# A change to a kernel

A Trainium2 kernel in raw Bass. Each change is traced through the code before it is run; then its result is given, and at the end why.

## The inputs

From the reference program:

~~~python
kernel_name = 'mk_gps_d1_gnn_r8_4ab911'
~~~

The reference program's inputs, by name, type and shape:

~~~text
x: float32 [1250, 1024]
src: int32 [20000]
dst: int32 [20000]
L0_gnn_W: float32 [1024, 1024]
L0_gnn_a: float32 [1, 2048]
L0_mix_proj_mat: float32 [64, 128]
L0_mix_wq: float32 [1024, 1024]
L0_mix_bq: float32 [1024]
L0_mix_wk: float32 [1024, 1024]
L0_mix_bk: float32 [1024]
L0_mix_wv: float32 [1024, 1024]
L0_mix_bv: float32 [1024]
L0_mix_wo: float32 [1024, 1024]
L0_mix_bo: float32 [1024]
L0_mix_ln1_g: float32 [1024]
L0_mix_ln1_b: float32 [1024]
L0_mix_w1: float32 [1024, 512]
L0_mix_b1: float32 [512]
L0_mix_w2: float32 [512, 1024]
L0_mix_b2: float32 [1024]
L0_mix_ln2_g: float32 [1024]
L0_mix_ln2_b: float32 [1024]
L0_ffn_w_gate: float32 [512, 1024]
L0_ffn_w_up: float32 [512, 1024]
L0_ffn_w_down: float32 [1024, 512]
~~~

## The kernel

This version passes the check below. Parts that the changes do not touch are left out, as marked.

~~~python
from contextlib import ExitStack
import concourse.bass as bass
import numpy as np
from concourse import mybir
ALU = mybir.AluOpType
ACT = mybir.ActivationFunctionType
AX = mybir.AxisListType
F32 = mybir.dt.float32
F32R = mybir.dt.float32r
BF16 = mybir.dt.bfloat16
FP16 = mybir.dt.float16
I32 = mybir.dt.int32
U16 = mybir.dt.uint16
N, D = 1250, 1024
E = 20000
T = 125
# ... lines 17 to 22 stand in the diff
HOT = 3
FF = 512
HEADS, DH, KMAP = 16, 64, 128
PAIRS = HEADS // 2
LN_EPS = 1e-5
GNN_EPS = 1e-5
SLOPE = 0.1
FLT_MAX = 3.4028234e38
# ... lines 31 to 34 left out
H_EXT = D + 2
H_COLS = H_EXT // 3
def f32(ap):
    return ap.bitcast(F32)
SIZES = {F32: 4, F32R: 4, I32: 4, BF16: 2, FP16: 2, U16: 2}
class Place:
    def __init__(self, nc, base, size):
        self.nc, self.at, self.end = nc, base, base + size
    def put(self, name, shape, dt):
        tensor = self.nc.alloc_sbuf_tensor_at(name, shape, dt, offset=self.at)
        self.at += (int(np.prod(shape[1:])) * SIZES[dt] + 31) // 32 * 32
        assert self.at <= self.end, name
        return tensor
class Core:
    def __init__(self, nc, stack, inputs, out):
        self.nc, self.stack, self.inp, self.out = nc, stack, inputs, out
        self.sems = []
        self.waits_passed = nc.alloc_semaphore(name="waits_passed")
        self.x_in = self.keep("x_in", [T, 2, D], F32)
        self.x_loaded = [nc.alloc_semaphore(name=f"x_loaded{i}") for i in range(2)]
        self.x_base = 0
        self.x_tiles = inputs["x"].rearrange("(i p) n -> i p n", p=T)
    def move(self, queue, out, rows_in, sem):
        queue.dma_start(out[0:T16], rows_in[0:T16]).then_inc(sem, 16)
        queue.dma_start(out[T16:T], rows_in[T16:T]).then_inc(sem, 16)
    def load_x(self, sp, i, slot):
        self.move(sp, self.x_in[:, slot, :], self.x_tiles[bass.ds(i, 1)].rearrange("a p n -> p (a n)"), self.x_loaded[slot])
    def wait_x(self, engine, i, slot):
        engine.wait_ge(self.x_loaded[slot], self.x_base + MOVED + MOVED // 2 * (i - slot))
# ... lines 64 to 77 left out
    def wo_lo(self, dve, k):
        hi, lo = self.wo_parts(k)
# ... lines 80 to 89 left out
    def sem(self, name):
        self.sems.append(self.nc.alloc_semaphore(name=name))
        return self.sems[-1]
# ... lines 93 to 96 left out
    def keep(self, name, shape, dt):
        return self.stack.enter_context(self.nc.sbuf_tensor(name, shape, dt))
def spread(vector, rows):
    return vector.rearrange("(a n) -> a n", a=1).to_broadcast([rows, vector.shape[0]])
def count_and_second_norm(core):
    nc, inp = core.nc, core.inp
    x2_hi, x2_lo = core.x2_hi, core.x2_lo
    with ExitStack() as ctx:
        over_hi, over_first_lo, over_lo, over_keys = core.late_hi(), core.early_lo(), core.late_lo(), core.keys_place()
        def ps(name, shape):
            return ctx.enter_context(nc.psum_tensor(name, shape, F32))
# ... lines 108 to 123 left out
        junk = over_lo.put("junk", [T, D], BF16)
# ... lines 125 to 158 left out
        s_z = core.sem("z4_ready")
# ... lines 160 to 234 left out
        def _(act):
            def first_stats(i):
# ... lines 237 to 243 left out
                act.activation(junk[:], xr[i][:], ACT.Square, bias=core.negmean[:, col],
                               accum_out=core.var[:, col]).then_inc(s_stat, 1)
# ... lines 246 to 256 left out
            def affine(i):
                if i >= 2:
                    act.wait_ge(s_lo, i - 1)
                for k in range(K8):
# ... lines 261 to 264 left out
                    last = act.activation(x2[:, i % 2, k, :], p_t[:, k // 4, (k % 4) * T:(k % 4 + 1) * T], ACT.Identity,
                                          scale=g, bias=b)
# ... lines 267 to 288 left out
        def _(dve):
# ... lines 290 to 326 left out
            def keep_lo(i):
                dve.wait_ge(s_hi, i + 1)
                cols = slice(i * T, (i + 1) * T)
                dve.tensor_tensor(x2_lo[:, :, cols], x2[:, i % 2], f32(x2_hi[:, :, cols]), ALU.subtract).then_inc(s_lo, 1)
            with dve.register("chunks_done") as done, dve.register("first_chunk") as r0, dve.register("past_chunk") as r1:
                dve.reg_mov(done, 0)
                def tile_onehots(t):
                    first, past = groups_of(dve, t, (r0, r1))
                    with dve.Fori(first, past, HOT) as g:
                        before = dve.snap(done, min_val=0, max_val=NT * (CHUNKS + HOT))
                        for j in range(HOT):
                            dve.wait_ge(s_used, before + j + 1)
                            at = bass.ds(g + j, 1)
# ... lines 340 to 358 left out
        def _(pe):
            ident = core.ident
# ... lines 361 to 379 left out
            def transposes(i):
                pe.wait_ge(s_z, i + 1)
# ... lines 382 to 390 left out
            with pe.register("chunks_done") as done, pe.register("first_chunk") as r0, pe.register("past_chunk") as r1:
                pe.reg_mov(done, 0)
                def count_tile(t):
# ... lines 394 to 397 left out
                    first, past = groups_of(pe, t, (r0, r1))
# ... lines 399 to 406 left out
                    for n, (a, w) in enumerate(THIRDS):
# ... lines 408 to 411 left out
                pe.transpose(p_cols[:, 0:COLUMN_COUNT], core.vectors[:], ident[0:COLUMN_COUNT, 0:COLUMN_COUNT]).then_inc(s_vt, 1)
# ... lines 413 to 416 left out
def attend_over_edges(core):
    nc, inp = core.nc, core.inp
# ... lines 419 to 440 stand in the diff
        s_z = core.sem("scores_ready")
        s_y = core.sem("leaky_ready")
        s_e = core.sem("edge_exp_ready")
        s_a = core.sem("edge_weights_ready")
        s_ahi = core.sem("a_hi_ready")
        s_alo = core.sem("a_lo_ready")
# ... lines 447 to 450 left out
        s_hp = core.sem("above_zero_ready")
        s_elu = core.sem("elu_ready")
# ... lines 453 to 462 stand in the diff
        def _(sp):
            def load_counts(i):
                core.move(sp, counts[:, i % SLOTS], core.counts_dram[i], s_cnt[i % SLOTS])
# ... lines 466 to 472 stand in the diff
                core.load_wo(sp, k)
            sp.wait_ge(core.attention_stored, 16 * PAIRS)
            for p in range(2):
                core.load_attention(sp, p, p)
            for i in range(NT):
                if i + SLOTS < NT:
                    sp.wait_ge(s_a, parts_of(i))
                    load_counts(i + SLOTS)
                if i < NT - 1:
                    store(i)
# ... lines 483 to 493 stand in the diff
            def add_x(i):
                pool.wait_ge(s_elu, i + 1)
                pool.wait_ge(s_xb, i + 1)
                if i >= 2:
                    pool.wait_ge(s_st[i % 2], MOVED * (i // 2))
                pool.tensor_tensor(gnn[:, i % 2, :], high[:].rearrange("p a n -> p (a n)")[:, 0:D], x_in[:, i % 2, :],
                                   ALU.add).then_inc(s_gnn, 1)
            weights_lo(1)
            pool.wait_ge(s_b2, MOVED)
# ... lines 503 to 506 left out
                add_x(i)
            add_b2(NT - 1)
# ... lines 509 to 542 stand in the diff
                exps(i + 1)
                weights_hi(i + 1)
                if i >= 2:
# ... lines 546 to 548 left out
            elu_parts(NT - 2)
        @block.vector
        def _(dve):
# ... lines 552 to 577 stand in the diff
                dve.tensor_scalar(rsum[:, 0:1], p_o[0:T, i % 2, 2, D - 2 * H_COLS:D - 2 * H_COLS + 1], GNN_EPS, None,
                                  ALU.add).then_inc(s_rs, 1)
                dve.wait_ge(s_rs, 2 * i + 1)
                dve.reciprocal(rsum[:, 1:2], rsum[:, 0:1]).then_inc(s_rs, 1)
                dve.wait_ge(s_rs, 2 * i + 2)
                dve.tensor_scalar(low[:], p_o[0:T, i % 2, :, 0:H_COLS], rsum[:, 1:2], 0.0, ALU.mult, ALU.min).then_inc(s_m, 1)
            def elu_sum(i):
                dve.wait_ge(s_em, i + 1)
# ... lines 586 to 595 stand in the diff
                weights(i + 1)
                if i >= 2:
                    elu_parts(i - 2)
                    elu_sum(i - 2)
            core.attention_lo(dve, 0)
            core.wo_lo(dve, 0)
            elu_parts(NT - 2)
# ... lines 603 to 632 stand in the diff
COLUMNS = ["L0_mix_ln1_g", "L0_mix_ln1_b", "L0_mix_bk", "L0_mix_bv", "L0_mix_bq", "L0_mix_ln2_g", "L0_mix_ln2_b",
           "L0_mix_b1"]
COLUMN_AT = {name: slice(n * K8, n * K8 + (FF // 128 if name == "L0_mix_b1" else K8)) for n, name in enumerate(COLUMNS)}
COLUMN_COUNT = COLUMN_AT["L0_mix_b1"].stop
STEPS = 5
CHUNK = 2 * T
V_GROUPS = [(0, 3), (3, 3), (6, 4)]
def linear_attention_and_node_features(core):
    nc, inp = core.nc, core.inp
    x2_hi, x2_lo = core.x2_hi, core.x2_lo
    with ExitStack() as ctx:
        early_lo, late_hi, late_lo, keys = core.early_lo(), core.late_hi(), core.late_lo(), core.keys_place()
        w_in, w_hi, w_lo = core.mix_in, core.mix_hi, core.mix_lo
        h_hi, h_lo, gnn_w_hi, gnn_w_lo = core.h_hi, core.h_lo, core.w_hi, core.w_lo
# ... lines 647 to 657 left out
        whole = late_hi.put("whole_turns", [128, 2, 512], F32)
        part = late_hi.put("part_turn", [128, 2, 512], F32)
        away = whole
        cs = late_hi.put("cos_sin", [128, 2, 1024], F32)
        cs_hi = late_hi.put("cos_sin_hi", [128, 2, 1024], F32R)
        cs_lo = late_hi.put("cos_sin_lo", [128, 2, 1024], F32R)
        kv_t = late_lo.put("kv_t", [128, 4, 128], F32)
# ... lines 665 to 671 stand in the diff
        p_tr = banks[:, 3].rearrange("p (b t) -> p b t", b=4)
        PIECES = 12
        TERNARY_AT = {5: range(0, 3), 6: range(3, 6), 7: range(6, 9), 8: range(9, 12)}
        TURNS_AT = ((0, 1), (0, 6), (1, 3))
        LAST_PAIR = PAIRS - 1
        x_in = core.x_in
        over_values, over_keys, over_in, over_x2 = core.values_place(), core.keys_place(), core.in_place(), core.x2_rest()
# ... lines 679 to 697 stand in the diff
            return k if k < len(w_raw) else k - len(w_raw)
        def lows_done(engine, k):
            engine.wait_ge(s_gwlo, k + 1)
# ... lines 701 to 729 left out
        s_a = core.sem("a_loaded")
# ... lines 731 to 742 left out
        s_sc = core.sem("weight_scale_step")
        s_tern = core.sem("ternary_step")
# ... lines 745 to 751 stand in the diff
            rows = D * 128 // weight.shape[1]
            return weight[part * rows:(part + 1) * rows, :].rearrange("(a p) n -> p a n", p=128)
        def in_slot(n):
            return f_in[:, n % 2, :].rearrange("p (a n) -> p a n", a=1 if n % PIECES < 8 else 2)
        block = ctx.enter_context(nc.Block())
        def done(j, k):
            return 2 * STEPS * j + k + 1
        def slot_free(engine, sem, j, k):
            if isinstance(j, int) and j == 0 and k < 2:
                return
            engine.wait_ge(sem, 2 * STEPS * j + k - 1)
# ... lines 763 to 779 left out
        def _(sp):
# ... lines 781 to 783 left out
            for p in range(2):
                sp.wait_ge(core.counts_stored[p], MOVED * NT // 2)
                core.load_x(sp, p, p)
            def store(j):
                sp.wait_ge(s_atk, STEPS * j + STEPS)
                sp.dma_start(core.attn_dram[bass.ds(j * 128, 128), :], attn_t[:]).then_inc(s_st, 16)
# ... lines 790 to 794 left out
            def store_piece(n):
                sp.wait_ge(s_wk, n + 1)
                which, part = divmod(n, 4)
                sp.dma_start(core.ternary_dram[which][:, part * D:(part + 1) * D], turned[:, n % 2, :]).then_inc(s_tst[n % 2], 16)
            def load_w(k):
                sp.dma_start(w_raw[raw_slot(k)], inp["L0_gnn_W"][k * 128:(k + 1) * 128, :]).then_inc(s_gw[raw_slot(k)], 16)
            for k in range(3):
                sp.wait_ge(s_wlo[k], PAIRS)
# ... lines 803 to 813 left out
            core.move(sp, a_lr, inp["L0_gnn_a"].to_broadcast([T, 2 * D]), s_a)
            sp.wait_ge(s_xt, 3)
            core.load_x(sp, 4, 0)
            store(LAST_PAIR)
            for i in range(4, NT + 3):
# ... lines 819 to 828 stand in the diff
            pool.memset(half_pi[:], HALF_PI).then_inc(s_zero, 1)
            def split_lo(which, j):
                pool.wait_ge(s_whi[which], j + 1)
                pool.tensor_tensor(w_lo[which][:], w_in[which][:], f32(w_hi[which][:]), ALU.subtract).then_inc(s_wlo[which], 1)
            def keep_lo(j, k):
                pool.wait_ge(s_cshi, done(j, k))
                pool.tensor_tensor(full(cs_lo, k), full(cs, k), f32(full(cs_hi, k)), ALU.subtract).then_inc(s_cslo[0], 1)
            pool.wait_ge(s_proj, 32)
            pool.tensor_scalar(proj[:], proj[:], 1.0 / (DH ** 0.5 * 2 * 3.141592653589793), None, ALU.mult).then_inc(s_prep, 1)
# ... lines 838 to 840 left out
            pool.tensor_tensor(proj_lo[:], proj[:], f32(proj_hi[:]), ALU.subtract).then_inc(s_prep, 1)
            pool.wait_ge(s_prep, 3)
            for n, half in enumerate((proj_lo, proj_hi)):
                pool.tensor_tensor(proj_both[:, n], f32(half[:, 0]), f32(half[:, 1]), ALU.add).then_inc(s_prep, 1)
            def load_piece(n):
                pool.dma_start(in_slot(n), piece(n % PIECES)).then_inc(s_f[n % 2], 16)
# ... lines 847 to 866 left out
            pool.wait_ge(s_at, STEPS * PAIRS)
            pool.memset(f32(h_hi[:, :, D:D + 1]), 1.0).then_inc(s_ones, 1)
            pool.memset(f32(h_hi[:, :, D + 1:]), 0.0).then_inc(s_ones, 1)
            lows_done(pool, 7)
            pool.memset(f32(h_lo[:, :, D:]), 0.0).then_inc(s_ones, 1)
            pool.tensor_copy(core.ident_b[:], core.ident[:]).then_inc(s_ib, 1)
            for n in range(6, PIECES + 2):
                pool.wait_ge(s_mag, n - 1)
                load_piece(n)
                if n == 9:
                    pool.wait_ge(core.attention_stored, 16 * PAIRS)
# ... lines 878 to 883 left out
        def _(act):
# ... lines 885 to 950 left out
            def keep_turned(n):
                act.wait_ge(s_wt, n + 1)
                if n >= 2:
                    act.wait_ge(s_tst[n % 2], 16 * (n // 2))
                act.activation(turned[:, n % 2, :].rearrange("p (b t) -> p b t", b=8), p_wt[:], ACT.Copy).then_inc(s_wk, 1)
            def keep_xt_hi(i):
                act.wait_ge(s_xt, i + 1)
                if i >= 2:
                    act.wait_ge(s_h, i - 1)
                act.activation(xt_hi[i % 2][:].rearrange("p (a k) t -> p a (k t)", a=2), p_xt(i)[:, :, 0:4 * T],
                               ACT.Copy).then_inc(s_thi, 1)
# ... lines 962 to 1067 left out
            keep_xt_hi(3)
# ... lines 1069 to 1072 left out
            keep_xt_hi(4)
            normalise(5)
# ... lines 1075 to 1088 stand in the diff
                a, w = THIRDS[n]
                dve.wait_ge(s_kqhi, 6 * j + (3 if which == QUERY else 0) + n + 1)
                if which == QUERY:
                    for h in range(2):
                        head, other = slice(h * DH, (h + 1) * DH), slice((1 - h) * DH, (2 - h) * DH)
                        last = dve.scalar_tensor_tensor(q_both[other, h, a:a + w], p_w[head, n, 0:w], bias[which][head, bass.ds(j, 1)],
                                                        f32(q_both[head, h, a:a + w]), ALU.add, ALU.subtract)
                    last.then_inc(s_qlo, 1)
                else:
                    dve.scalar_tensor_tensor(k_lo[:, a:a + w], p_w[:, n, 0:w], bias[which][:, bass.ds(j, 1)], f32(k_hi[:, a:a + w]),
                                             ALU.add, ALU.subtract).then_inc(s_klo, 1)
            def keep_v(j, group):
                first, count = V_GROUPS[group]
                dve.wait_ge(s_trhi, 4 * j + group + 1)
                dve.tensor_tensor(v_both[:, first:first + count, :, 1], p_tr[0:T, 0:count, :].rearrange("p i (h d) -> p i h d", h=2),
                                  f32(v_both[:, first:first + count, :, 0]), ALU.subtract).then_inc(s_trlo, 1)
            def add_kv(j):
                dve.wait_ge(s_kvs, 2 * j + 1)
                dve.scalar_tensor_tensor(kv_sum[:], p_tr[:, :, 0:DH], 1.0 / KMAP, kv_sum[:], ALU.mult, ALU.add).then_inc(s_kvs, 1)
# ... lines 1108 to 1113 left out
            def add_attention(j, c):
                dve.wait_ge(s_atc, STEPS * j + c + 1)
                for h in range(2):
                    head, other = slice(h * DH, (h + 1) * DH), slice((1 - h) * DH, (2 - h) * DH)
                    here = attn_t[head, c * CHUNK:(c + 1) * CHUNK]
                    last = dve.tensor_tensor(here, here, p_at(c)[other, h * CHUNK:(h + 1) * CHUNK], ALU.add)
                last.then_inc(s_atk, 1)
            def phases(j, k):
                dve.wait_ge(s_p, done(j, k))
                slot_free(dve, s_cs, j, k)
                dve.tensor_scalar(flat(whole, k), flat(p_p, k), MAGIC, -MAGIC, ALU.add, ALU.add).then_inc(s_whole, 1)
                dve.wait_ge(s_whole, done(j, k))
                dve.tensor_tensor(flat(part, k), flat(p_p, k), flat(whole, k), ALU.subtract).then_inc(s_part, 1)
            def keep_lo(j, k):
                dve.wait_ge(s_cshi, done(j, k))
                dve.tensor_tensor(full(cs_lo, k), full(cs, k), f32(full(cs_hi, k)), ALU.subtract).then_inc(s_cslo[1], 1)
            def low_of_w(k):
                dve.wait_ge(s_gwhi, k + 1)
                dve.tensor_tensor(gnn_w_lo[:, k, :], w_raw[raw_slot(k)], f32(gnn_w_hi[:, k, :]), ALU.subtract).then_inc(s_gwlo, 1)
# ... lines 1133 to 1135 left out
            for which in (KEY, QUERY):
                dve.wait_ge(s_whi[which], 1)
                dve.tensor_tensor(w_lo[which][:], w_in[which][:], f32(w_hi[which][:]), ALU.subtract).then_inc(s_wlo[which], 1)
# ... lines 1139 to 1161 left out
            def ternary_piece(n):
                which = n // 4
                scale = w_scale[:, which:which + 1]
# ... lines 1165 to 1234 left out
            dve.wait_ge(s_a, MOVED)
# ... lines 1236 to 1238 left out
            keep_xt_lo(2)
            add_attention(j, 3)
# ... lines 1241 to 1247 stand in the diff
                if i == 5:
                    dve.wait_ge(s_tot, 1)
                    dve.tensor_reduce(w_scale[:], p_tot[:, 0:PIECES].rearrange("p (w q) -> p w q", w=3), AX.X, ALU.add).then_inc(s_sc, 1)
                    dve.wait_ge(s_sc, 1)
                    dve.tensor_scalar(core.w_mean[:], w_scale[:], 1.0 / (FF * D), 1e-5, ALU.mult, ALU.max).then_inc(s_sc, 1)
                    dve.wait_ge(s_sc, 2)
                    dve.reciprocal(w_scale[:], core.w_mean[:]).then_inc(s_sc, 1)
# ... lines 1255 to 1260 stand in the diff
                a, w = THIRDS[n]
                if first == 0:
                    pe.wait_ge(s_wlo[which], j + 1)
                for k in range(first, past):
                    for m, (left, right) in enumerate(((w_lo, x2_hi), (w_hi, x2_lo), (w_hi, x2_hi))):
                        last = pe.matmul(p_w[:, n, 0:w], left[which][:, k, :], right[:, k, a:a + w],
                                         start=(k == 0 and m == 0), stop=(k == K8 - 1 and m == 2))
                if past == K8:
                    last.then_inc(s_prod, 1)
            def value_run(j, n, first=0, past=K8):
                if first == 0:
                    pe.wait_ge(s_qlo, 3 * j - 2 + n)
                product(VALUE, j, n, first, past)
# ... lines 1274 to 1313 left out
            def accumulate_kv(j, k):
# ... lines 1315 to 1319 left out
                hi, lo = keys_view(cs_hi, k % 2), keys_view(cs_lo, k % 2)
# ... lines 1321 to 1382 left out
            def products(i):
                pe.wait_ge(s_tlo, i + 1)
                pe.wait_ge(s_hdone, i - 1)
                at = dict(zip(TURNS_AT, TERNARY_AT.get(i - 1, ())))
# ... lines 1387 to 1394 left out
            def turn(n):
# ... lines 1396 to 1399 left out
                for b in range(8):
                    at = b if n < 8 else b % 2 * 4 + b // 2
# ... lines 1402 to 1478 left out
            transposes(3)
            first_products(2, range(half, K8))
# ... lines 1481 to 1486 stand in the diff
    W1_PARTS = K8 // 2
    F4 = FF // 128
    g2, b2c = core.cols[:, COLUMN_AT["L0_mix_ln2_g"]], core.cols[:, COLUMN_AT["L0_mix_ln2_b"]]
    b1c = core.cols[:, COLUMN_AT["L0_mix_b1"]]
    with ExitStack() as ctx:
        def sb(name, shape, dt=F32):
            return ctx.enter_context(nc.sbuf_tensor(name, shape, dt))
        raw, at_in = core.raw, core.at_in
        w_rest = sb("wo_rest", [128, 2, K8 - 1, D], F32R)
        core.wo_parts = lambda k: (core.wo_first[:, 0], core.wo_first[:, 1]) if k == 0 else (w_rest[:, 0, k - 1], w_rest[:, 1, k - 1])
# ... lines 1497 to 1501 left out
        junk = sb("junk6", [T, D], BF16)
        small = sb("small6", [T, 4])
        rsum = sb("last_row_sum", [T, 2])
        p_o = [core.psum[:, 0:2], core.psum[:, 6:8]]
# ... lines 1506 to 1509 left out
        low = x1[:, 8:10].rearrange("p a n -> p (a n)")[:, 0:3 * H_COLS].rearrange("p (a n) -> p a n", a=3)
        high = x1[:, 6:8].rearrange("p a n -> p (a n)")[:, 0:3 * H_COLS].rearrange("p (a n) -> p a n", a=3)
        gnn = x1[:, 5]
# ... lines 1513 to 1521 left out
        s_alo = core.at_lo_ready
# ... lines 1523 to 1528 left out
        s_z = core.sem("first_z7_ready")
# ... lines 1530 to 1557 left out
        def _(act):
# ... lines 1559 to 1570 left out
            def stats(i):
# ... lines 1572 to 1575 left out
                act.activation(junk[:], x1[:, i, :], ACT.Square, bias=core.negmean[:, col],
                               accum_out=core.var[:, col]).then_inc(s_stat, 1)
# ... lines 1578 to 1616 left out
        def _(dve):
            def add(i):
# ... lines 1619 to 1624 left out
                dve.scalar_tensor_tensor(x1[:, i, :].rearrange("p (b n) -> p b n", b=2), p_o[i % 2][0:T], 1.0,
                                         xn[:, i % 2].rearrange("p (b n) -> p b n", b=2), ALU.mult, ALU.add,
                                         accum_out=core.mean[:, i:i + 1]).then_inc(s_x1, 1)
# ... lines 1628 to 1706 left out
        def sb(name, shape, dt=F32):
            return ctx.enter_context(nc.sbuf_tensor(name, shape, dt))
        def ps(name, shape, dt=F32):
# ... lines 1710 to 1731 left out
        junk = sb("junk7", [T, D], BF16)
# ... lines 1733 to 1749 left out
        s_z = core.sem("z7_ready")
# ... lines 1751 to 2192 left out
def gps_layer_kernel(nc, inputs, out):
    with ExitStack() as stack:
        core = Core(nc, stack, inputs, out)
        core.ident = core.keep("ident", [128, 128], F32)
        core.ident_ready = core.sem("ident_ready")
        core.mean = core.keep("row_sums", [T, NT], F32)
        core.negmean = core.keep("neg_means", [T, NT], F32)
        core.var = core.keep("variances", [T, NT], F32)
        core.root = core.keep("roots", [T, NT], F32)
        core.tmp = core.keep("first_rstd", [T, NT], F32)
        core.rstd = core.keep("rstd", [T, NT], F32)
        core.rstd2 = core.keep("rstd2", [T, NT], F32)
        core.ln_scale = core.keep("ln_scale", [T, NT], F32)
        core.ln_shift = core.keep("ln_shift", [T, NT], F32)
        core.xn_shift = core.keep("xn_shift", [T, NT], F32)
        core.gnn_dram = nc.dram_tensor("gnn_dram", (NT, T, D), F32).ap()
        core.counts_dram = nc.dram_tensor("counts_dram", (NT, T, NT, T), U16).ap()
        core.attn_dram = nc.dram_tensor("attn_dram", (D, N), F32).ap()
        core.ternary_dram = [nc.dram_tensor(f"ternary_dram{n}", (128, FF * D // 128), BF16).ap() for n in range(3)]
        core.ident_b = core.keep("ident_b", [128, 128], BF16)
        core.minus_half = core.keep("minus_half", [T, NT], F32)
        core.c1 = core.keep("hidden_bias", [128, FF // 128], F32)
        core.w_mean = core.keep("w_mean", [128, 3], F32)
        core.w_scale = core.keep("w_scale", [128, 3], F32)
        core.mag = core.keep("magnitude_sums", [128, 12], F32)
        core.al = core.keep("al", [T, NT], F32)
        core.ar = core.keep("ar", [T, NT], F32)
        core.vectors = core.keep("vectors", [COLUMN_COUNT, 128], F32)
        core.vectors_loaded = core.sem("vectors_loaded")
# ... lines 2222 to 2227 stand in the diff
        core.wo_hi_ready, core.wo_lo_ready, core.at_hi_ready, core.at_lo_ready, core.last_attended, core.first_transposed = (
            nc.alloc_semaphore(name=name) for name in ("wo_hi_ready", "wo_lo_ready", "at_hi_ready", "at_lo_ready",
                                                       "last_tile_attended", "first_z7_transposed"))
        core.mix_loaded, core.mix_hi_ready, core.mix_lo_ready = (
            [nc.alloc_semaphore(name=f"{what}_{n}") for n in "vkq"] for what in ("weights_loaded", "weights_hi", "weights_lo"))
        with ExitStack() as gnn:
            core.attn_t = gnn.enter_context(nc.sbuf_tensor("attn_t", [128, N], F32, side="right"))
            core.h_hi = gnn.enter_context(nc.sbuf_tensor("h_hi", [T, NT, H_EXT], F32R, side="right"))
            hi_at = nc.sbuf_top
            core.h_lo = gnn.enter_context(nc.sbuf_tensor("h_lo", [T, NT, H_EXT], F32R, side="right"))
            lo_at = nc.sbuf_top
            h_bytes, two_tiles, half_mix, keys_bytes = 4 * NT * H_EXT // 32 * 32, 8224, 2 * 4 * D, 2 * 5024
            x2_at = (nc.sbuf_base + 31) // 32 * 32
            with nc.sbuf_tensor("x2", [128, 2 * K8 * N], F32R) as x2:
# ... lines 2242 to 2247 stand in the diff
                    core.in_place = lambda: Place(nc, mixes_at + 2 * half_mix + keys_bytes, half_mix)
                    core.early_hi = lambda: Place(nc, hi_at, two_tiles)
                    core.late_hi = lambda: Place(nc, hi_at + two_tiles, h_bytes - two_tiles)
# ... lines 2251 to 2256 stand in the diff
                    lo_v, lo_k, hi_v, hi_k = (values.put(f"mix_{name}", shape, F32R) for name in ("lo_v", "lo_k", "hi_v", "hi_k"))
                    hi_q, lo_q = (first_h.put(f"mix_{name}", shape, F32R) for name in ("hi_q", "lo_q"))
# ... lines 2259 to 2268 stand in the diff
            core.wo_first = prefetch.enter_context(nc.sbuf_tensor("wo_first", [128, 2, D], F32R))
            core.at_hi = [prefetch.enter_context(nc.sbuf_tensor("at_hi0", [128, K8, T], F32R))]
# ... lines 2271 to 2277 stand in the diff
        core.w1_lo = stack.enter_context(nc.sbuf_tensor("w1_lo", [128, K8, FF], F32R, side="right"))
        project_attention(core)
# ... lines 2280 to 2301 left out
~~~

## The check

Each version is built for the chip and then run in the instruction-level simulator with its race detector on. The run must end, and the outputs must be finite and agree with the reference within bounds. A version can fail by a data race, a semaphore race, a deadlock, NaN or inf, wrong values, a read of memory that it has not written, or a refusal by the build. The simulator fills memory that was never written with NaN and refuses most reads of bytes that still belong to an earlier tile. The race detector takes semaphore waits and drains, with what follows from them, as order. Queue order serves between TensorE's matmuls and transposes, except in the row-tile case below; on another engine it does not order a compute instruction's write after an earlier compute instruction's read, whatever the distance. It also counts as data races, when nothing orders them, two engines on one PSUM bank and 32-partition quadrant, reads included; two matmuls from different row tiles of one tiling mode into one bank and quadrant; and two Pool instructions in which different Q7 cores both read or both write the same 16 partitions, the cores being counted from each operand's start partition. A wait on an engine's compute instruction covers its earlier compute instructions. Most reads of SBUF or PSUM bytes last written under another tensor's name are refused, padding included.

## Change 1, to the kernel above

~~~diff
--- before.py
+++ after.py
@@ -17,6 +17,8 @@
 NT = N // T
 T16 = T // 16 * 16
 MOVED = 32
+HALF_D = NT // 2
+HALF = HALF_D * T
 K8 = D // 128
 CHUNKS = E // T
 EDGE_ROWS = CHUNKS // 2
@@ -419,22 +421,35 @@
     h_hi, h_lo = core.h_hi, core.h_lo
     SLOTS = 3
     with ExitStack() as ctx:
-        def sb(name, shape, dt=F32):
-            return ctx.enter_context(nc.sbuf_tensor(name, shape, dt))
+        place = Place(nc, core.attend_at, core.last_piece_at - core.attend_at)
+        b2 = place.put("b2", [T, D], F32)
         al_all = core.attn_t[0:T]
-        counts = sb("counts", [T, SLOTS, NT, T], U16)
-        z = sb("z", [T, 2, NT, T])
-        a_hi = sb("a_hi", [T, 2, NT, T], F32R)
-        a_lo = sb("a_lo", [T, 2, NT, T], F32R)
+        counts = core.counts
+        odd = [place.put(name, [T, NT, T], dt) for name, dt in (("z1", F32), ("a_hi1", F32R), ("a_lo1", F32R))]
         x_in = core.x_in
-        low = sb("low", [T, 3, H_COLS])
-        high = sb("high", [T, 3, H_COLS])
-        gnn = sb("gnn", [T, 2, D])
-        rsum = sb("rsum", [T, 2])
-        b2 = sb("b2", [T, D])
-        warm = sb("exp_table_warm", [T, 1])
+        low = place.put("low", [T, 3, H_COLS], F32)
+        high = place.put("high", [T, 3, H_COLS], F32)
+        gnn = core.keys_place().put("gnn", [T, 2, D], F32)
+        rsum = place.put("rsum", [T, 2], F32)
         p_o = core.psum[:, 0:6].rearrange("p (a b) n -> p a b n", a=2)
-        p_al0 = core.psum[:, 6, 0:T]
+        last_h = core.last_h_of(core.psum)
+        AL_AT = [None] + [(6 + (i - 1) // 4, (i - 1) % 4) if i < NT - 1 else (3, 0) for i in range(1, NT)]
+        def kept_in(kind, i, first, past):
+            if i % 2:
+                return odd[kind][:, first:past].rearrange("p d s -> p (d s)")
+            whole = core.first_weights[kind][:, :, 0:HALF]
+            return whole[:, 1, (first - HALF_D) * T:(past - HALF_D) * T] if first else whole
+        def like(i, first, ap):
+            if i % 2 or first:
+                return ap.rearrange("p d s -> p (d s)")
+            return ap.rearrange("p (h d) s -> p h (d s)", h=2)
+        def stationary(kind, i, d):
+            if i % 2:
+                return odd[kind][:, d, :]
+            return core.first_weights[kind][:, d // HALF_D, d % HALF_D * T:(d % HALF_D + 1) * T]
+        s_hhi9 = core.sem("last_h_hi_kept")
+        s_dots9 = core.sem("last_dot_products_done")
+        s_h9 = core.sem("last_h_lo_kept")
         s_al = core.sem("al_spread_in_psum")
         s_alk = core.sem("al_spread_kept")
         s_cnt = [core.sem(f"counts_loaded{i}") for i in range(SLOTS)]
@@ -453,10 +468,11 @@
         s_gnn = core.sem("gnn_tile_ready")
         s_b2 = core.sem("b2_loaded")
         s_xb = core.sem("x_plus_b2_ready")
-        s_warm = core.sem("exp_table_loaded")
-        PARTS = [(0, 0, 5), (0, 5, NT)] + [(i, 0, NT) for i in range(1, NT)]
+        PARTS = [(0, HALF_D, NT - 1), (0, NT - 1, NT)] + [(i, 0, NT) for i in range(1, NT)]
         def parts_of(i):
             return i + 2
+        def wait_counts(engine, i):
+            engine.wait_ge(s_cnt[i % SLOTS], MOVED * (i // SLOTS + (1 if i % SLOTS else 0)))
         s_st = core.gnn_stored
         block = ctx.enter_context(nc.Block())
         @block.sync
@@ -466,7 +482,7 @@
             def store(i):
                 sp.wait_ge(s_gnn, i + 1)
                 core.move(sp, core.gnn_dram[i], gnn[:, i % 2, :], s_st[i % 2])
-            for i in range(SLOTS):
+            for i in range(1, SLOTS):
                 load_counts(i)
             core.move(sp, b2, spread(inp["L0_mix_b2"], T), s_b2)
             for k in range(RAW):
@@ -483,11 +499,13 @@
                     core.load_x(sp, (i + 2) % NT, i % 2)
             for p in range(2):
                 sp.wait_ge(s_st[p], MOVED * ((NT - p) // 2))
+            sp.wait_ge(core.ternary_stored[1], 16 * 6)
         @block.gpsimd
         def _(pool):
             def weights_lo(i):
                 pool.wait_ge(s_ahi, parts_of(i))
-                pool.tensor_tensor(a_lo[:, i % 2], z[:, i % 2], f32(a_hi[:, i % 2]), ALU.subtract).then_inc(s_alo, 1)
+                z, hi, lo = (kept_in(kind, i, 0, NT) for kind in range(3))
+                pool.tensor_tensor(lo, z, f32(hi), ALU.subtract).then_inc(s_alo, 1)
             def add_b2(i):
                 core.wait_x(pool, i, i % 2)
                 pool.tensor_tensor(x_in[:, i % 2, :], x_in[:, i % 2, :], b2[:], ALU.add).then_inc(s_xb, 1)
@@ -509,34 +527,31 @@
             pool.wait_ge(s_xb, NT)
         @block.scalar
         def _(act):
-            act.activation(warm[:], core.ident[0:T, 0:1], ACT.Exp).then_inc(s_warm, 1)
-            act.wait_ge(core.attention_stored, 16 * PAIRS)
-            act.wait_ge(s_al, 1)
-            act.activation(al_all[:, 0:T], p_al0[0:T], ACT.Copy).then_inc(s_alk, 1)
+            act.activation(h_hi[:, NT - 1:NT, 0:D], last_h, ACT.Copy).then_inc(s_hhi9, 1)
             def spread_kept():
-                act.wait_ge(s_al, 2)
-                for b in range(3):
-                    first, past = max(1, 4 * b), min(4 * b + 4, NT)
-                    last = act.activation(al_all[:, first * T:past * T], p_o[0:T, 1, b, (first - 4 * b) * T:(past - 4 * b) * T], ACT.Copy)
+                act.wait_ge(s_al, 1)
+                for bank, first, past in ((6, 1, 5), (7, 5, 9), (3, 9, 10)):
+                    last = act.activation(al_all[:, first * T:past * T], core.psum[0:T, bank, 0:(past - first) * T], ACT.Copy)
                 last.then_inc(s_alk, 1)
             def exps(n):
                 i, first, past = PARTS[n]
                 act.wait_ge(s_y, n + 1)
-                act.activation(z[:, i % 2, first:past], z[:, i % 2, first:past], ACT.Exp, scale=-1.0).then_inc(s_e, 1)
+                z = kept_in(0, i, first, past)
+                act.activation(z, z, ACT.Exp, scale=-1.0).then_inc(s_e, 1)
             def weights_hi(n):
                 i, first, past = PARTS[n]
                 act.wait_ge(s_a, n + 1)
                 if i >= 2:
                     act.wait_ge(s_o, i - 1)
-                act.activation(a_hi[:, i % 2, first:past], z[:, i % 2, first:past], ACT.Copy).then_inc(s_ahi, 1)
+                act.activation(kept_in(1, i, first, past), kept_in(0, i, first, past), ACT.Copy).then_inc(s_ahi, 1)
             def elu_parts(i):
                 act.wait_ge(s_m, i + 1)
                 act.wait_ge(s_gnn, i)
                 act.activation(high[:], p_o[0:T, i % 2, :, 0:H_COLS], ACT.Relu, scale=rsum[:, 1:2]).then_inc(s_hp, 1)
                 act.activation(low[:], low[:], ACT.Exp).then_inc(s_em, 1)
             exps(0)
+            weights_hi(0)
             exps(1)
-            weights_hi(0)
             weights_hi(1)
             spread_kept()
             for i in range(1, NT):
@@ -552,26 +567,46 @@
             def scores(n):
                 i, first, past = PARTS[n]
                 w = past - first
-                dve.wait_ge(s_alk, 1 if i == 0 else 2)
+                if past == NT:
+                    dve.wait_ge(s_dots9, 2)
+                if i:
+                    dve.wait_ge(s_alk, 1)
                 if i >= 2:
                     dve.wait_ge(s_alo, parts_of(i - 2))
-                here = z[:, i % 2, first:past]
-                dve.tensor_tensor(here, al_all[:, i * T:(i + 1) * T].rearrange("p (a s) -> p a s", a=1).to_broadcast([T, w, T]),
-                                  core.ar[:, first:past].rearrange("p (d a) -> p d a", a=1).to_broadcast([T, w, T]),
-                                  ALU.add).then_inc(s_z, 1)
+                here = kept_in(0, i, first, past)
+                al = al_all[:, i * T:(i + 1) * T]
+                if i % 2 or first:
+                    dve.tensor_tensor(here.rearrange("p (d s) -> p d s", d=w), al.rearrange("p (a s) -> p a s", a=1).to_broadcast([T, w, T]),
+                                      core.ar[:, first:past].rearrange("p (d a) -> p d a", a=1).to_broadcast([T, w, T]),
+                                      ALU.add).then_inc(s_z, 1)
+                else:
+                    shape = [T, 2, HALF_D, T]
+                    dve.tensor_tensor(here.rearrange("p h (d s) -> p h d s", d=HALF_D),
+                                      al.rearrange("p (a b s) -> p a b s", a=1, b=1).to_broadcast(shape),
+                                      core.ar[:, 0:NT].rearrange("p (h d a) -> p h d a", h=2, a=1).to_broadcast(shape),
+                                      ALU.add).then_inc(s_z, 1)
                 dve.wait_ge(s_z, n + 1)
                 dve.scalar_tensor_tensor(here, here, SLOPE, here, ALU.mult, ALU.max).then_inc(s_y, 1)
             def weights(n):
                 i, first, past = PARTS[n]
-                here = z[:, i % 2, first:past]
+                here = kept_in(0, i, first, past)
                 dve.wait_ge(s_e, n + 1)
-                dve.wait_ge(s_cnt[i % SLOTS], MOVED * (i // SLOTS + 1))
-                dve.scalar_tensor_tensor(here, here, FLT_MAX, counts[:, i % SLOTS, first:past], ALU.min, ALU.mult).then_inc(s_a, 1)
+                wait_counts(dve, i)
+                dve.scalar_tensor_tensor(here, here, FLT_MAX, like(i, first, counts[:, i % SLOTS, first:past]), ALU.min, ALU.mult
+                                         ).then_inc(s_a, 1)
             def first_weights_lo(n):
-                i, first, past = PARTS[n]
+                z, hi, lo = (kept_in(kind, *PARTS[n]) for kind in range(3))
                 dve.wait_ge(s_ahi, n + 1)
-                dve.tensor_tensor(a_lo[:, i, first:past], z[:, i, first:past], f32(a_hi[:, i, first:past]),
-                                  ALU.subtract).then_inc(s_alo, 1)
+                dve.tensor_tensor(lo, z, f32(hi), ALU.subtract).then_inc(s_alo, 1)
+            def last_dots():
+                dve.wait_ge(s_hhi9, 1)
+                for n, dot in enumerate((core.al, core.ar)):
+                    dve.wait_ge(s_dots9, n)
+                    dve.scalar_tensor_tensor(core.dot_junk[:], last_h, 1.0, core.a_lr[:, n * D:(n + 1) * D].rearrange("p (b n) -> p b n", b=2),
+                                             ALU.mult, ALU.mult, accum_out=dot[:, NT - 1:NT]).then_inc(s_dots9, 1)
+            def last_h_lo():
+                dve.tensor_tensor(h_lo[:, NT - 1:NT, 0:D].rearrange("p a (b n) -> p (a b) n", b=2), last_h,
+                                  f32(h_hi[:, NT - 1:NT, 0:D]).rearrange("p a (b n) -> p (a b) n", b=2), ALU.subtract).then_inc(s_h9, 1)
             def elu_parts(i):
                 dve.wait_ge(s_o, i + 1)
                 dve.wait_ge(s_hp, i)
@@ -586,10 +621,12 @@
                 dve.wait_ge(s_hp, i + 1)
                 dve.scalar_tensor_tensor(high[:], low[:], -1.0, high[:], ALU.add, ALU.add).then_inc(s_elu, 1)
             scores(0)
+            last_dots()
+            weights(0)
             scores(1)
-            weights(0)
+            first_weights_lo(0)
+            last_h_lo()
             weights(1)
-            first_weights_lo(0)
             first_weights_lo(1)
             for i in range(1, NT):
                 scores(i + 1)
@@ -603,30 +640,37 @@
             elu_sum(NT - 2)
         @block.tensor
         def _(pe):
-            for i in range(NT):
-                to = p_al0[0:T] if i == 0 else p_o[0:T, 1, i // 4, (i % 4) * T:(i % 4 + 1) * T]
-                last = pe.matmul(to, core.al[:, i:i + 1].to_broadcast([T, T]),
-                                 core.ident[0:T, 0:T], start=True, stop=True)
-                if i == 0:
-                    last.then_inc(s_al, 1)
-            last.then_inc(s_al, 1)
+            def third(i, n, ds):
+                cols = slice(n * H_COLS, (n + 1) * H_COLS)
+                for d in ds:
+                    for m, (left, right) in enumerate(((2, h_hi), (1, h_lo), (1, h_hi))):
+                        last = pe.matmul(p_o[0:T, i % 2, n, 0:H_COLS], stationary(left, i, d), right[:, d, cols],
+                                         start=(d == 0 and m == 0), stop=(d == NT - 1 and m == 2))
+                return last
             def products(part):
                 i, first, past = PARTS[part]
                 pe.wait_ge(s_alo, part + 1)
+                if i == 0 and past == NT:
+                    pe.wait_ge(s_h9, 1)
                 if i >= 2:
                     pe.wait_ge(s_em, i - 1)
                     pe.wait_ge(s_hp, i - 1)
                 for n in range(3):
-                    cols = slice(n * H_COLS, (n + 1) * H_COLS)
-                    for d in range(first, past):
-                        for m, (left, right) in enumerate(((a_lo, h_hi), (a_hi, h_lo), (a_hi, h_hi))):
-                            last = pe.matmul(p_o[0:T, i % 2, n, 0:H_COLS], left[:, i % 2, d, :], right[:, d, cols],
-                                             start=(d == 0 and m == 0), stop=(d == NT - 1 and m == 2))
+                    last = third(i, n, range(first, past))
                 if past == NT:
                     last.then_inc(s_o if i < NT - 1 else core.last_attended, 1)
+            third(0, 0, range(HALF_D))
+            third(0, 1, range(HALF_D))
+            pe.wait_ge(s_dots9, 2)
+            for i in range(1, NT):
+                bank, at = AL_AT[i]
+                last = pe.matmul(core.psum[0:T, bank, at * T:(at + 1) * T], core.al[:, i:i + 1].to_broadcast([T, T]),
+                                 core.ident[0:T, 0:T], start=True, stop=True)
+            last.then_inc(s_al, 1)
+            third(0, 2, range(HALF_D))
             for part in range(len(PARTS)):
                 if part == 2:
-                    pe.wait_ge(s_alk, 2)
+                    pe.wait_ge(s_alk, 1)
                 products(part)
 VALUE, KEY, QUERY = 0, 1, 2
 MIX_WEIGHTS = ["L0_mix_wv", "L0_mix_wk", "L0_mix_wq"]
@@ -665,7 +709,7 @@
         kv_sum = late_lo.put("kv_sum", [128, 4, DH], F32)
         kv_both = late_lo.put("kv_both", [128, 4, 2, DH], F32R)
         attn_t = core.attn_t
-        banks = ctx.enter_context(nc.psum_tensor("pairs_and_h", [128, 8, 512], F32))
+        banks = core.psum
         p_w, p_p, p_kv = banks[:, 0:3], banks[:, 4:6], banks[:, 6:8]
         def p_at(c):
             return p_kv[:, (c + 1) % 2]
@@ -679,19 +723,21 @@
         xt = [[over_values.put(f"xt_{half}{i}", [128, K8, T], F32R) for half in ("hi", "lo")] for i in range(2)]
         xt_hi, xt_lo = [[pair[half] for pair in xt] for half in range(2)]
         w_raw = [w_in[n][:].rearrange("p k n -> p (k n)") for n in range(3)] + [over_keys.put(f"w_raw{n}", [128, D], F32)[:] for n in (3, 4)]
-        a_lr = core.keys_place().put("a_lr", [T, 2 * D], F32)
+        a_lr = core.a_lr
         f_in = over_in.put("f_in", [128, 2, D], F32)
         ternary = over_x2.put("ternary_out", [128, 3, D], BF16)
+        below = over_x2.put("below", [128, D], BF16)
+        junk = core.dot_junk = over_x2.put("dot_junk", [T, 2, 512], BF16)
         turned = over_x2.put("ternary_turned", [128, 2, D], BF16)
-        below = over_x2.put("below", [128, D], BF16)
-        junk = over_x2.put("dot_junk", [T, 2, 512], BF16)
         ones = core.attn_t[:, 0:128]
         mag = core.mag
         w_scale = core.w_scale
         p_tot = banks[:, 6]
         p_wt = banks[:, 7].bitcast(BF16).rearrange("p (b t) -> p b t", b=8)
+        zf, af_hi, af_lo = (tensor[:, 0, 0:HALF] for tensor in core.first_weights)
+        p_al0 = banks[0:T, 6, 0:T]
         def p_h(i):
-            return banks[0:T, 2 * (i % 2):2 * (i % 2) + 2]
+            return core.last_h_of(banks) if i == NT - 1 else banks[0:T, 2 * (i % 2):2 * (i % 2) + 2]
         def p_xt(i):
             return banks[:, 2:4] if i < 2 else banks[:, 4:6]
         def raw_slot(k):
@@ -745,7 +791,11 @@
         s_ib = core.sem("ident_b_ready")
         s_wt = core.sem("ternary_transposed")
         s_wk = core.sem("ternary_transposed_kept")
-        s_tst = [core.sem(f"ternary_stored{i}") for i in range(2)]
+        s_tst = core.ternary_stored
+        s_al0 = core.sem("al_of_tile_0_in_psum")
+        s_al0k = core.sem("al_of_tile_0_kept")
+        s_first = core.sem("first_weights_step")
+        s_cnt0 = core.sem("counts_of_tile_0_loaded")
         def piece(n):
             which, part = divmod(n, 4)
             weight = inp[("L0_ffn_w_gate", "L0_ffn_w_up", "L0_ffn_w_down")[which]]
@@ -819,10 +869,12 @@
                 if 4 < i < NT + 2:
                     sp.wait_ge(s_xt, i - 1)
                     core.load_x(sp, i % NT, i % 2)
+                if i == NT + 2:
+                    sp.wait_ge(s_tern, 2 * PIECES)
+                    core.move(sp, core.counts[:, 0], core.counts_dram[0], s_cnt0)
                 for n in TERNARY_AT.get(i - 4, ()):
                     store_piece(n)
-            for p in range(2):
-                sp.wait_ge(s_tst[p], 16 * PIECES // 2)
+            sp.wait_ge(s_tst[0], 16 * PIECES // 2)
         @block.gpsimd
         def _(pool):
             pool.memset(proj[:], 0.0).then_inc(s_zero, 1)
@@ -1075,14 +1127,22 @@
             magnitudes(8, 9)
             keep_h_hi(3)
             magnitudes(10, 11)
-            for i in range(5, NT + 1):
-                if i < NT:
-                    keep_xt_hi(i)
+            for i in range(5, NT):
+                keep_xt_hi(i)
                 if i + 1 < NT:
                     normalise(i + 1)
                 for n in TERNARY_AT.get(i - 2, ()):
                     keep_turned(n)
                 keep_h_hi(i - 1)
+            act.wait_ge(s_al0, 1)
+            act.activation(core.attn_t[0:T, 0:T], p_al0, ACT.Copy).then_inc(s_al0k, 1)
+            keep_turned(PIECES - 3)
+            keep_turned(PIECES - 2)
+            act.wait_ge(s_first, 2)
+            act.activation(zf, zf, ACT.Exp, scale=-1.0).then_inc(s_first, 1)
+            act.wait_ge(s_first, 4)
+            act.activation(af_hi, zf, ACT.Copy).then_inc(s_first, 1)
+            keep_turned(PIECES - 1)
         @block.vector
         def _(dve):
             def keep_run(which, j, n):
@@ -1241,7 +1301,7 @@
             keep_h(1)
             add_attention(j, 4)
             keep_xt_lo(3)
-            for i in range(3, NT + 1):
+            for i in range(3, NT):
                 keep_h(i - 1)
                 if i + 1 < NT:
                     keep_xt_lo(i + 1)
@@ -1255,6 +1315,19 @@
                     dve.wait_ge(s_sc, 3)
                 for n in TERNARY_AT.get(i, ()):
                     ternary_piece(n)
+            dve.wait_ge(s_al0k, 1)
+            dve.tensor_tensor(zf.rearrange("p (d s) -> p d s", d=HALF_D),
+                              core.attn_t[0:T, 0:T].rearrange("p (a s) -> p a s", a=1).to_broadcast([T, HALF_D, T]),
+                              core.ar[:, 0:HALF_D].rearrange("p (d a) -> p d a", a=1).to_broadcast([T, HALF_D, T]),
+                              ALU.add).then_inc(s_first, 1)
+            dve.wait_ge(s_first, 1)
+            dve.scalar_tensor_tensor(zf, zf, SLOPE, zf, ALU.mult, ALU.max).then_inc(s_first, 1)
+            dve.wait_ge(s_first, 3)
+            dve.wait_ge(s_cnt0, MOVED)
+            dve.scalar_tensor_tensor(zf, zf, FLT_MAX, core.counts[:, 0, 0:HALF_D].rearrange("p d s -> p (d s)"), ALU.min,
+                                     ALU.mult).then_inc(s_first, 1)
+            dve.wait_ge(s_first, 5)
+            dve.tensor_tensor(af_lo, zf, f32(af_hi), ALU.subtract).then_inc(s_first, 1)
         @block.tensor
         def _(pe):
             def product(which, j, n, first=0, past=K8):
@@ -1481,6 +1554,9 @@
             for i in range(3, NT):
                 if i + 1 < NT:
                     transposes(i + 1)
+                else:
+                    pe.wait_ge(s_sc, 1)
+                    pe.matmul(p_al0, core.al[:, 0:1].to_broadcast([T, T]), core.ident[0:T, 0:T], start=True, stop=True).then_inc(s_al0, 1)
                 products(i)
 def project_attention(core):
     nc, inp, x1 = core.nc, core.inp, core.rows
@@ -2222,6 +2298,7 @@
         core.cols = core.keep("columns", [128, COLUMN_COUNT], F32)
         core.counts_stored = [nc.alloc_semaphore(name=f"counts_stored{i}") for i in range(2)]
         core.gnn_stored = [nc.alloc_semaphore(name=f"gnn_stored{i}") for i in range(2)]
+        core.ternary_stored = [nc.alloc_semaphore(name=f"ternary_stored{i}") for i in range(2)]
         core.attention_stored = nc.alloc_semaphore(name="attention_stored")
         core.attention_loaded = [nc.alloc_semaphore(name=f"attention_loaded{i}") for i in range(2)]
         core.raw_loaded = [nc.alloc_semaphore(name=f"raw_loaded{i}") for i in range(RAW)]
@@ -2242,6 +2319,7 @@
                 core.x2_hi, core.x2_lo = (x2[:, n * K8 * N:(n + 1) * K8 * N].rearrange("p (k n) -> p k n", k=K8) for n in range(2))
                 core.w_hi, core.w_lo = (x2[:, n * K8 * D:(n + 1) * K8 * D].rearrange("p (k n) -> p k n", k=K8) for n in range(2))
                 mixes_at = (nc.sbuf_base + 31) // 32 * 32
+                mixes_end = mixes_at + 3 * half_mix + keys_bytes
                 with nc.sbuf_tensor("mixes_and_keys", [128, (2 * half_mix + keys_bytes + half_mix) // 4], F32):
                     core.values_place = lambda: Place(nc, mixes_at, 2 * half_mix)
                     core.keys_place = lambda: Place(nc, mixes_at + 2 * half_mix, keys_bytes)
@@ -2251,6 +2329,12 @@
                     core.early_lo = lambda: Place(nc, lo_at, two_tiles)
                     core.late_lo = lambda: Place(nc, lo_at + two_tiles, h_bytes - two_tiles - 4 * D)
                     core.x2_rest = lambda: Place(nc, x2_at + 8 * K8 * D, 8 * K8 * (N - D))
+                    core.a_lr = core.keys_place().put("a_lr", [T, 2 * D], F32)
+                    core.first_weights = [nc.alloc_sbuf_tensor_at(name, [T, 2, 2 * K8 * T], dt, offset=mixes_at + 2528 * n)
+                                          for n, (name, dt) in enumerate((("z0", F32), ("a_hi0", F32R), ("a_lo0", F32R)))]
+                    core.counts = core.in_place().put("counts", [T, 3, NT, T], U16)
+                    core.last_piece_at = x2_at + 8 * K8 * D + 3 * 4 * D
+                    core.last_h_of = lambda banks: banks[0:T, 4:6]
                     values, ins, first_h = core.values_place(), core.in_place(), core.early_hi()
                     last_in = Place(nc, lo_at + h_bytes - 4 * D, 4 * D)
                     shape = [128, K8, 128]
@@ -2259,10 +2343,10 @@
                     core.mix_in = [ins.put("mix_in_v", shape, F32), ins.put("mix_in_k", shape, F32), last_in.put("mix_in_q", shape, F32)]
                     core.mix_hi, core.mix_lo = [hi_v, hi_k, hi_q], [lo_v, lo_k, lo_q]
                     count_and_second_norm(core)
+                    core.psum = stack.enter_context(nc.psum_tensor("rows_in_psum", [128, 8, 512], F32))
                     linear_attention_and_node_features(core)
                 core.renew_semaphores()
                 core.next_reading()
-            core.psum = stack.enter_context(nc.psum_tensor("rows_in_psum", [128, 8, 512], F32))
             prefetch = gnn.enter_context(ExitStack())
             core.raw = prefetch.enter_context(nc.sbuf_tensor("raw_weights", [128, RAW, D], F32))
             core.at_in = prefetch.enter_context(nc.sbuf_tensor("at_in", [128, 2, K8, T], F32))
@@ -2271,7 +2355,9 @@
             core.at_lo = [prefetch.enter_context(nc.sbuf_tensor("at_lo0", [128, K8, T], F32R))]
             core.wo_parts = lambda k: (core.wo_first[:, 0], core.wo_first[:, 1])
             prefetch = stack.enter_context(prefetch.pop_all())
-            attend_over_edges(core)
+            core.attend_at = (nc.sbuf_base + 31) // 32 * 32
+            with nc.sbuf_tensor("attending", [128, (mixes_end - nc.sbuf_base - 32) // 4], F32):
+                attend_over_edges(core)
             core.next_reading()
         core.rows = core.stack.enter_context(nc.sbuf_tensor("rows", [T, NT, D], F32, side="right"))
         core.w1_hi = stack.enter_context(nc.sbuf_tensor("w1_hi", [128, K8, FF], F32R, side="right"))
~~~

### Trace

1. Hunks in order.
 - Constants: `HALF_D`=5, `HALF`=625.
 - Attention setup: buffers move to `Place`s over the freed area; `z`, `a_hi` and `a_lo` split by parity; `al` spreads go to banks 6, 7 and 3; three tile-9 semaphores are added.
 - Attention bodies: `PARTS`, `wait_counts`, counts loads from 1, an `s_tst[1]` wait at the end, tile-9 split and dots, and a new PE order.
 - Linear block: `banks`=`core.psum`, x2_rest reordered, `p_h(9)` in banks 4-5, tile-0 half weights, `s_al0`, `s_al0k`, `s_first`, `s_cnt0`, loops shortened.
 - Top level: persistent `ternary_stored`, placed `a_lr`, `first_weights` and `counts`, earlier `core.psum`, and the `attending` reservation.

2. Do the even weights overlap each other? Each tensor has 4000 elements per partition, with its second half 8000 bytes in; bases differ by 2528.
 - Half 0: z 0-2500, hi 2528-5028, lo 5056-7556.
 - Half 1: z 8000-10500, hi 10528-13028, lo 13056-15556.
 The declared tails reach into the keys at 16384, but no access goes there. The used bytes are disjoint.

3. Is `xt` still live when `zf` is written? xt slot 0 covers 0-8000 and slot 1 covers 8000-16000. Tile 9 uses slot 1, so half 0 touches only slot 0, last read by `products(8)`. DVE waits `s_al0k`, ACT waits `s_al0`, and that increment sits on a matmul issued after `products(8)`. The Trainium skill (tensor engine page) states that matmuls start and complete in program order, so slot 0 is free. Half 1 is written only in the next block.

4. `p_al0` is bank 6, shared with `p_tot`. `pe.wait_ge(s_sc, 1)` follows the DVE reduction of `p_tot` at i=5. It also covers the earlier DVE writes of `al[:,0]`. `attn_t[0:T,0:T]` overlays `ones`; the ACT copy is behind `s_al0`, hence behind the total matmul. Concurrent turns use bank 7.

5. `p_h(9)` in banks 4-5 replaces `p_xt(9)`. `pe.wait_ge(s_tlo, 10)` covers the DVE low read, which itself needs the ACT high copy. ACT `keep_h_hi(8)` reads banks 0-1. No bank meets two engines.

6. Chain `s_first`: DVE 1, DVE 2, ACT exp 3, DVE weight 4, ACT copy 5, DVE low 6. Every consumer waits for the preceding number, and only one increment is possible at each point.

7. Could `keep_turned(11)` after this chain deadlock? It needs `s_tst[1]`≥80, i.e. `store_piece(9)`, which needs `s_wk`≥10, met by `keep_turned(9)` before the chain. SP first issues the counts move at i=12, after `s_tern`≥24; pieces 9-11 are made by DVE at i=8, before its `s_first` work. PE turn 11 needs `keep_turned(10)`, also before the chain. Progress exists.

8. Counts slot 0 takes 0-2500 of the `f_in` area. The count 2*PIECES = 24 fits two steps per piece; the step bodies are left out. The DRAM source is complete, since SP waited both `counts_stored` semaphores. Three slots take 7500 of 8192 bytes. DVE waits `s_cnt0`≥32 before reading.

9. Next-block counts: i=0 waits for 0, with data already landed; i=1 and i=2 wait 32; i=3 waits 32, the first load on `s_cnt[0]`; i=4 waits 64; i=9 waits 96 after loads 3, 6, 9. Reload 3 waits `s_a`≥2, both parts of tile 0. The numbers agree.

10. x2_rest: ternary 0-6144, below to 8192, junk to 10240, turned slot 0 to 12288, slot 1 to 14336, within 14464. `last_piece_at` is exactly +12288. SP waits six even stores before block end; the odd ones may still read slot 1, outside the new `Place`. The semaphore comes from `nc.alloc_semaphore`, not the renewed list, and ends at 96 = 16*6.

11. `Place` use: 4096 + 3*5024 + 2*4128 + 32 = 27456 bytes. Its start depends on `RAW`, which is left out, so the total cannot be formed. If `high` reaches `dot_junk`, its write still follows `s_m`, after `last_dots`; neither stale name is read. `attending` reaches to within about 32 bytes of `mixes_end`, past counts, which end 692 bytes before it.

12. `gnn` sits on `a_lr`. The first Pool write waits `s_elu`≥1, a DVE increment after both dots, so the reads of `a_lr` are done. `a_lr` was written under that name in the linear block.

13. Tile 9: ACT copies banks 4-5 to `h_hi`; DVE waits `s_hhi9`, so the two do not read a bank together. The second dot waits `s_dots9`≥1 for `dot_junk`. `last_h_lo` increments `s_h9`, waited before PE's d=9. The ACT copy gives `[T,1,1024]` from `[T,2,512]`: equal counts. Is that accepted? The old `keep_h_hi` body is left out; the printed lines show no rule against it.

14. PE order: `third(0,0)` and `third(0,1)` fill banks 0 and 1 for d 0-4. Spreads go to banks 6, 7 and 3 after `s_dots9`≥2, then `third(0,2)` to bank 2. `start` occurs once at d=0 per bank; parts 0 and 1 continue with d 5-8 and 9. The spreads clear bits only in their own banks. Part 2 writes banks 3-5 after `s_alk`≥1 and after part 1's `s_h9`. Accumulation is intact.

15. DVE/ACT order: scores(0), dots, weights(0) needing exps(0), scores(1), low(0) needing weights_hi(0), last_h_lo, weights(1) needing exps(1), low(1). ACT runs exps(0), hi(0), exps(1), hi(1), then the spread. No cycle. `s_ahi`, `s_alo` and `s_a` still count i+2 per tile.

16. Even tile 2: z reuse waits `s_alo`≥2; hi waits `s_o`≥1; Pool's lo waits `s_ahi`≥4, hence behind that. The `s_o` increment is after all thirds of tile 0. The score operands have three free dimensions, as in `keep_v`; `like` and `kept_in` both give [T,2,625].

17. The riskiest access is writing `zf` over live xt bytes, closed by the `s_al0` matmul between `products(8)` and `products(9)`. Residual doubts are unseen `RAW`, the semaphore total and the ACT shape. The forecast is a pass.

Verdict before the run: it passes the check (chance of passing: 77 in 100).

### Result

The version passed the check. It also gave the right result on a Trainium2 chip.

## Why change 1 passed

A near version failed with a data race:

~~~text
RaceCondition: Single-core race (core 0)
WRITE(b2_4888) without proper synchronization with prior op READ(ternary_turned_1828) that updates ternary_stored0 to 96, but this WRITE only waited on ternary_stored0 >= 80. Both are SDMA packets (numbered per (queue, engine) ring, over the whole run, in the order their producers registered them): prior is packets on HWDGE queue of SP (qSPDynamicHW) engines 0,1,2,3,4,5,6,7,8,9,10,11,12,13,14,15 (#130 on engine 0); current is packets on HWDGE queue of SP (qSPDynamicHW) engines 0,1,2,3,4,5,6,7,8,9,10,11,12,13,14,15 (#136 on engine 0): the two DMAs spray these bytes over their engines differentl [cut]
[cut]
~~~

From that version to this one:

~~~diff
--- before.py
+++ after.py
@@ -422,5 +422,6 @@
     SLOTS = 3
     with ExitStack() as ctx:
-        place = Place(nc, core.attend_at, core.junk_at - core.attend_at)
+        place = Place(nc, core.attend_at, core.last_piece_at - core.attend_at)
+        b2 = place.put("b2", [T, D], F32)
         al_all = core.attn_t[0:T]
         counts = core.counts
@@ -431,5 +432,4 @@
         gnn = core.keys_place().put("gnn", [T, 2, D], F32)
         rsum = place.put("rsum", [T, 2], F32)
-        b2 = place.put("b2", [T, D], F32)
         p_o = core.psum[:, 0:6].rearrange("p (a b) n -> p a b n", a=2)
         last_h = core.last_h_of(core.psum)
@@ -500,5 +500,5 @@
             for p in range(2):
                 sp.wait_ge(s_st[p], MOVED * ((NT - p) // 2))
-                sp.wait_ge(core.ternary_stored[p], 16 * 6)
+            sp.wait_ge(core.ternary_stored[1], 16 * 6)
         @block.gpsimd
         def _(pool):
@@ -727,7 +727,7 @@
         f_in = over_in.put("f_in", [128, 2, D], F32)
         ternary = over_x2.put("ternary_out", [128, 3, D], BF16)
+        below = over_x2.put("below", [128, D], BF16)
+        junk = core.dot_junk = over_x2.put("dot_junk", [T, 2, 512], BF16)
         turned = over_x2.put("ternary_turned", [128, 2, D], BF16)
-        below = over_x2.put("below", [128, D], BF16)
-        junk = core.dot_junk
         ones = core.attn_t[:, 0:128]
         mag = core.mag
@@ -875,4 +875,5 @@
                 for n in TERNARY_AT.get(i - 4, ()):
                     store_piece(n)
+            sp.wait_ge(s_tst[0], 16 * PIECES // 2)
         @block.gpsimd
         def _(pool):
@@ -2333,6 +2334,5 @@
                                           for n, (name, dt) in enumerate((("z0", F32), ("a_hi0", F32R), ("a_lo0", F32R)))]
                     core.counts = core.in_place().put("counts", [T, 3, NT, T], U16)
-                    core.junk_at = x2_at + 8 * K8 * D + 3 * 4 * D
-                    core.dot_junk = Place(nc, core.junk_at, 2 * D).put("dot_junk", [T, 2, 512], BF16)
+                    core.last_piece_at = x2_at + 8 * K8 * D + 3 * 4 * D
                     core.last_h_of = lambda banks: banks[0:T, 4:6]
                     values, ins, first_h = core.values_place(), core.in_place(), core.early_hi()
~~~

The weakest place is the SBUF reused while the last ternary stores still read `turned`. Those stores come last in the linear block, and `b2` is loaded early in the next.

In the near version `turned` stood right after `ternary`, at 6144 to 10240 of `x2_rest`, inside a `Place` ending at +12288, and `b2` was the last buffer put. The wait for six stores stood at the end of the attention block. The message names the pair: the `b2` write had waited for `ternary_stored0 >= 80`, while the last even store's read of `turned` raises it to 96.

Here `turned` slot 0 is 10240 to 12288, and `sp.wait_ge(s_tst[0], 16 * PIECES // 2)` waits for 96 before the linear block ends. Slot 1 starts at 12288, exactly `core.last_piece_at`, so its stores may finish later; `sp.wait_ge(core.ternary_stored[1], 16 * 6)` collects them. `b2` is now first in the `Place`. That also likely keeps its unguarded early load off `dot_junk`, which `last_dots` still writes; the distance depends on the left-out `RAW`.

The deciding rule, from the message and the skill's DMA page, is that one queue does not order two DMAs that spray the shared bytes over their engines differently; the full completion count does.

The trace in hindsight. The forecast was right. Step 10 decided it: slot 0 at 10240 to 12288 is guarded by 96, and slot 1 begins at the `Place` end. Step 11 left the start open because of `RAW`, and asked about `high` over `dot_junk` but not about `b2`, the buffer loaded earliest; its place at the front is what the trace passed over. Steps 8 and 13 rested on left-out bodies (ternary step counts, the old `keep_h_hi`), and step 7 on the unprinted turn waits. The pass settles that the build finds the space and accepts the ACT shape, and that the run does not deadlock; the chip result agrees on the output.

To carry over. When a change lets a later block's buffers overlap the source of stores still in flight, place each store slot against the new region in bytes, and for every slot inside it find a wait for the full final count before the first new write, including a DMA on the same queue that sprays those bytes over its engines differently.
